# A change to a kernel

A Trainium2 kernel in raw Bass. Each change is traced through the code before it is run; then its result is given, and at the end why.

## The inputs

The reference program's inputs, by name, type and shape:

~~~text
x: float32 [6250, 256]
src: int32 [206250]
dst: int32 [206250]
L0_gnn_W: float32 [256, 256]
L0_gnn_attn_l: float32 [4, 64]
L0_gnn_attn_r: float32 [4, 64]
L0_gnn_bias: float32 [256]
L0_mix_Wq: float32 [256, 256]
L0_mix_bq: float32 [256]
L0_mix_Wk: float32 [256, 256]
L0_mix_bk: float32 [256]
L0_mix_Wv: float32 [256, 256]
L0_mix_bv: float32 [256]
L0_mix_Wo: float32 [256, 256]
L0_mix_bo: float32 [256]
L0_mix_W1: float32 [256, 1024]
L0_mix_b1: float32 [1024]
L0_mix_W2: float32 [1024, 256]
L0_mix_b2: float32 [256]
L0_mix_ln1_g: float32 [256]
L0_mix_ln1_b: float32 [256]
L0_mix_ln2_g: float32 [256]
L0_mix_ln2_b: float32 [256]
L0_ffn_router_w1: float32 [256, 128]
L0_ffn_router_b1: float32 [128]
L0_ffn_router_w2: float32 [128, 6]
L0_ffn_router_b2: float32 [6]
L0_ffn_expert_w1: float32 [6, 256, 256]
L0_ffn_expert_b1: float32 [6, 256]
L0_ffn_expert_w2: float32 [6, 256, 256]
L0_ffn_expert_b2: float32 [6, 256]
L0_ffn_expert_w3: float32 [6, 256, 256]
L0_ffn_expert_b3: float32 [6, 256]
~~~

## The kernel

This version passes the check below. Parts that the changes do not touch are left out, as marked.

~~~python
from contextlib import ExitStack
import concourse.bass as bass
from concourse import mybir
N, D, E, H, HD = 6250, 256, 206250, 4, 64
P = 125
NT = N // P
TE = 128
PAIR = 2
NP = -(-E // (TE * PAIR))
EPAD = NP * PAIR * TE
BATCH = 4
BODY = 4
SLOTS = BATCH * BODY
SB = BATCH // PAIR
ROUNDS = -(-(NP + NT) * PAIR // SLOTS)
CH = -(-(ROUNDS * SLOTS // PAIR + 4) // 128)
ROW = D + H
# ... lines 18 to 21 left out
NE = 6
MT = 2
NJ = NT // MT
EPS = 1e-5
AU = 5
HALF = NP // 2
# ... lines 28 to 35 stand in the diff
    def start(self, base):
        self.base, self.n = base, 0
    def __call__(self, instruction):
# ... lines 39 to 44 stand in the diff
    ALU = mybir.AluOpType
    ACT = mybir.ActivationFunctionType
    AX = mybir.AxisListType.X
    ds = bass.ds
    feat_d = nc.dram_tensor("feat_d", (N, ROW), fp32, kind="Internal").ap()
    xn_d = nc.dram_tensor("xn_d", (N, D), fp32, kind="Internal").ap()
    xT_d = nc.dram_tensor("xT_d", (NT * 128, 2 * P), fp32, kind="Internal").ap()
    base_d = nc.dram_tensor("base_d", (N, D), fp32, kind="Internal").ap()
# ... lines 53 to 55 left out
    ctx, tables, early, mixer, experts = ExitStack(), ExitStack(), ExitStack(), ExitStack(), ExitStack()
    with ctx:
        def sb(name, shape, dt=fp32, where=ctx):
            return where.enter_context(nc.sbuf_tensor(name, shape, dt))
        def sem(name):
            return ctx.enter_context(nc.semaphore(name))
        ident = sb("ident", [128, 128])
        ones = sb("ones", [128, 128])
        zero = sb("zero", [128, ROW])
        iota = sb("iota", [128, P])
# ... lines 66 to 68 left out
        wq = sb("wq", [128, 2, D])
# ... lines 70 to 78 left out
        rows = sb("rows", [128, 9, D])
        BK, BV, BO, B2, G1, E1, G2, E2, GB = range(9)
# ... lines 81 to 87 left out
        dstt = sb("dstt", [128, CH * 128, PAIR])
        blk = sb("blk", [1, CH * 128 + SB], i32)
# ... lines 90 to 96 left out
        below = sb("below", [128, HALF], fp32, tables)
        sg = sb("sg", [128, 2, PAIR * TE], i32, tables)
        dg = sb("dg", [128, 2, PAIR * TE], i32, tables)
        sf = sb("sf", [128, PAIR * TE], fp32, tables)
        df = sb("df", [128, PAIR * TE], fp32, tables)
        lr = sb("lr", [128, 2, D], fp32, tables)
        prod = sb("prod", [128, 2, D], fp32, tables)
# ... lines 104 to 110 stand in the diff
        xn = sb("xn", [P, AU, D], fp32, early)
        xT = sb("xT", [128, AU, 2 * P], fp32, early)
        fe = sb("fe", [P, AU, ROW + H], fp32, early)
# ... lines 114 to 120 left out
        gmax = sb("gmax", [128, 16], fp32, early)
        early.close()
        kb = sb("kb", [P, 2, D], fp32, mixer)
# ... lines 124 to 137 stand in the diff
        zs = sb("zs", [P, 64], fp32, mixer)
        mixer.close()
        mb = sb("mb", [P, MT, D], fp32, experts)
# ... lines 141 to 152 left out
        bank = [ctx.enter_context(nc.psum_tensor(f"bank{i}", [128, 512], fp32)) for i in range(8)]
# ... lines 154 to 183 left out
        s_idx = [sem(f"s_idx{i}") for i in range(BODY)]
        s_g = [sem(f"s_g{i}") for i in range(BODY)]
        s_S = sem("s_S")
        s_st = sem("s_st")
        s_ste = sem("s_ste")
        s_er = sem("s_er")
        s_zch = sem("s_zch")
        s_arg = sem("s_arg")
        s_w = sem("s_w")
        s_msg = sem("s_msg")
        s_sum = sem("s_sum")
        s_acc = sem("s_acc")
# ... lines 196 to 201 left out
        s_ka = [sem(f"s_ka{i}") for i in range(2)]
        s_kch = sem("s_kch")
        s_kv = sem("s_kv")
# ... lines 205 to 210 stand in the diff
        s_qe = sem("s_qe")
        s_qp = sem("s_qp")
        s_pa = sem("s_pa")
        s_at = sem("s_at")
        s_pT = sem("s_pT")
        s_aT = sem("s_aT")
        s_po = sem("s_po")
        s_res = sem("s_res")
# ... lines 219 to 228 stand in the diff
        s_sd2 = sem("s_sd2")
# ... lines 230 to 235 stand in the diff
        m_b = sem("m_b")
        m_em = sem("m_em")
# ... lines 238 to 266 left out
        def settle(engine):
            engine.sem_inc(s_turn, 1)
        @block.sync
        def _(sp):
            with nc.allow_non_contiguous_dma("first destination of each pair, biases by partition"):
                sp.dma_start(first[:, :], dst2[:, 0:1].rearrange("t e -> e t")).then_inc(s_first, 16)
# ... lines 273 to 275 left out
            for to, of in gl:
                sp.dma_start(to, of).then_inc(s_gload, 16)
            def load_x(t, u):
                sp.dma_start(xin[:, u, :], x[ds(t * P, P), :]).then_inc(s_xin[u], 16)
            for u in range(AU):
                load_x(u, u)
            sp.wait_ge(s_tix, 1)
            with nc.allow_non_contiguous_dma("steps from partitions to a row"):
                sp.dma_start(blk_d[0, :].rearrange("(c p) -> p c", p=128), tpi[:, 1, :]).then_inc(s_blk, 16)
            sp.wait_ge(s_blk, 16)
            sp.dma_start(blk[:, SB:], blk_d[:, :]).then_inc(s_blk, 16)
            def store_xn(i, u):
                sp.wait_ge(s_xn, i * AU + u + 1)
                sp.dma_start(xn_d[ds((i * AU + u) * P, P), :], xn[:, u, :]).then_inc(s_xns[u], 16)
# ... lines 290 to 315 left out
            for to, of in wl:
                sp.dma_start(to, of).then_inc(s_wload, 16)
            with nc.allow_non_contiguous_dma("biases by partition"):
                for to, of in nl:
                    sp.dma_start(to, of).then_inc(s_wload, 16)
            for u in range(AU):
                sp.wait_ge(s_xts[u], 32 * (NT // AU))
                sp.wait_ge(s_xns[u], 16 * (NT // AU))
            sp.wait_ge(s_nt, 1)
            with sp.Fori(0, KV_ROUNDS) as i:
                for u in range(2):
                    sp.wait_ge(s_kmm[u], i)
# ... lines 328 to 352 stand in the diff
                sp.dma_start(mb[:, :, :], base_d[ds(j * MT * P, MT * P), :].rearrange("(s p) n -> p s n", p=P)
                             ).then_inc(m_b, 16)
            def store_out(j):
                sp.wait_ge(m_oa, MT * NE * (j + 1))
                sp.dma_start(out[ds(j * MT * P, MT * P), :].rearrange("(s p) n -> p s n", p=P), mx[:, 1, :, :]
# ... lines 358 to 365 left out
            sp.wait_ge(m_st, 16 * NJ)
        @block.gpsimd
        def _(pool):
            pool.memset(ident[:, :], 0.0).then_inc(s_const, 1)
# ... lines 370 to 388 left out
            def gather(bt, k):
                pool.wait_ge(s_idx[bt], k + 1)
                settle(pool)
                for j in range(bt * BATCH, (bt + 1) * BATCH):
                    pool.indirect_dma_start(G[:, j, :], None, feat_d,
                                            bass.IndirectOffsetOnAxis(ap=idx[:, j:j + 1], axis=0)
                                            ).then_inc(s_g[bt], 16)
            for bt in range(BODY):
                gather(bt, 0)
            with pool.Fori(0, ROUNDS - 1) as k:
                for bt in range(BODY):
                    pool.wait_ge(s_sum, SB * (k * BODY + bt + 2))
                    gather(bt, k + 1)
        @block.scalar
        def _(act):
            with act.Fori(0, NT // AU) as i:
                act.wait_ge(s_mv, i + 1)
                act.activation(rstd[:, 0, :], mv[:, :, 1], ACT.Sqrt, bias=eps[0:P, :]).then_inc(s_sd, 1)
                for u in range(AU):
# ... lines 408 to 412 left out
                    act.activation(xT[:, u, :], bank[4 + u % 2][:, 0:2 * P], ACT.Copy).then_inc(s_xte, 1)
                    act.wait_ge(s_xte, t + 1)
                    act.dma_start(xT_d[ds(t * 128, 128), :], xT[:, u, :]).then_inc(s_xts[u], 16)
                    act.wait_ge(s_f, t + 1)
                    act.wait_ge(s_nd, i * AU)
                    act.activation(fe[:, u, :], bank[6 + u % 2][0:P, 0:ROW + H], ACT.Copy).then_inc(s_fe, 1)
                    act.wait_ge(s_fe, t + 1)
                    act.dma_start(feat_d[ds(t * P, P), :], fe[:, u, 0:ROW]).then_inc(s_xts[u], 16)
            def indices(bt, k):
                act.activation(idx[:, bt * BATCH:(bt + 1) * BATCH],
                               srct[:, ds(k * (SLOTS // PAIR) + bt * SB, SB), :].rearrange("p s u -> p (s u)"),
                               ACT.Copy).then_inc(s_idx[bt], 1)
# ... lines 425 to 463 stand in the diff
                act.wait_ge(mean_var, m + 1)
                act.activation(zs[:, column + 2:column + 3], zs[:, column + 1:column + 2], ACT.Sqrt,
# ... lines 466 to 505 stand in the diff
            def row_deviations(j):
                act.wait_ge(m_mv, j + 1)
                act.activation(mw[:, :, 1, 0:1], mw[:, :, 0, 1:2], ACT.Sqrt, bias=eps[0:P, :]).then_inc(m_sd, 1)
            def rows_T(j):
                act.wait_ge(m_fT, j + 1)
                act.wait_ge(m_c, j)
                act.activation(mfT[:, 0, :, :].rearrange("p c n -> p (c n)"), bank[0][:, 0:2 * MT * P],
                               ACT.Copy).then_inc(m_fe, 1)
            def router_hidden(j):
                act.wait_ge(m_r, j + 1)
                act.activation(mrh[:, :], bank[1][:, 0:MT * P], ACT.Relu, bias=rb1c[:, :]).then_inc(m_rr, 1)
            def router_exps(j):
                act.wait_ge(m_lm, j + 1)
                act.activation(mw[:, :, 3, 0:NE], mw[:, :, 2, 0:NE], ACT.Exp).then_inc(m_le, 1)
                act.wait_ge(m_d, j + 1)
                act.activation(mw[:, :, 8, 0:1], mw[:, :, 7, 0:1], ACT.Exp).then_inc(m_de, 1)
            def weights_T(j):
                act.wait_ge(m_wT, j + 1)
                act.wait_ge(m_bb, j)
                act.activation(wtT[:, :, :], bank[2][0:NE, 128:128 + MT * P].rearrange("p (s n) -> p s n", s=MT),
                               ACT.Copy).then_inc(m_we, 1)
            def place(j):
                act.wait_ge(m_fe, j + 1)
                act.wait_ge(m_h1, j * NE)
                act.activation(mfT[:, 1, :, :], mfT[:, 0, :, :], ACT.Copy).then_inc(m_c, 1)
            def relus(j, e, which):
                done, to, at_bank, bias, done_r, read = (
                    (m_h1, h1, 3, eb1c, m_h1r, m_h2) if which == 1 else (m_h2, h2, 4, eb2c, m_h2r, m_o))
                act.wait_ge(done, j * NE + e + 1)
# ... lines 535 to 570 left out
        def _(dve):
# ... lines 572 to 584 left out
            dve.tensor_tensor(pos[:, 0, :], first[:, :], pos[:, 1, :], ALU.add).then_inc(s_pos, 1)
# ... lines 586 to 619 left out
            with dve.Fori(0, NT // AU) as i:
# ... lines 621 to 631 left out
                for u in range(AU):
                    dve.wait_ge(s_xns[u], i * 16)
                    dve.wait_ge(s_xt, i * AU + u)
                    dve.tensor_scalar(xn[:, u, :], xin[:, u, :], mv[:, u, 0:1], rstd[:, 1, u:u + 1],
                                      ALU.subtract, ALU.mult).then_inc(s_xn, 1)
                for u in range(AU):
                    dve.wait_ge(s_fe, i * AU + u + 1)
                    dve.tensor_copy(nodes[:, ds(i * AU + u, 1), :], fe[:, u:u + 1, D:ROW + H]).then_inc(s_nd, 1)
# ... lines 640 to 645 left out
            dve.tensor_scalar(gmax[0:H, 8:8 + H], ident[0:H, 0:H], gmax[0:H, 5:6], None, ALU.mult).then_inc(s_gm, 1)
# ... lines 647 to 657 left out
            nch(dve.tensor_tensor(ntmp[:, 0, :], flat, nodep[:, 0, :], ALU.subtract))
            nch(dve.tensor_copy(nodep[:, 1, :], ntmp[:, 0, :]))
            nch(dve.tensor_tensor(ntmp[:, 1, :], ntmp[:, 0, :], nodep[:, 1, :], ALU.subtract))
            for u in range(AU):
                dve.wait_ge(s_xns[u], 16 * (NT // AU))
# ... lines 663 to 685 stand in the diff
                zch(dve.tensor_tensor(arg[:, 0, :, :], slots[:, :, D:ROW], er[:, :, 0:H], ALU.add))
                zch(dve.scalar_tensor_tensor(out=arg[:, 1, :, :], in0=arg[:, 0, :, :], scalar=0.2,
# ... lines 688 to 705 stand in the diff
                m = i * 2 + u
                dve.wait_ge(s_kmm[u], i + 1)
                dve.wait_ge(s_ka[u], i)
                kch.start(m)
                dve.tensor_tensor(vb[:, u, :, 0:128], bank[4][0:P, D:2 * D].rearrange("p (c n) -> p c n", c=2),
                                  rows[0:P, BV, :].rearrange("p (c n) -> p c n", c=2), ALU.add)
                kch(dve.tensor_tensor(kb[:, u, :], bank[4][0:P, 0:D], rows[0:P, BK, :], ALU.add))
                dve.tensor_scalar(ke[:, u, :], kb[:, u, :], 0.0, None, ALU.min).then_inc(s_km, 1)
            def keys_phi(i, u):
                dve.wait_ge(s_ke, i * 2 + u + 1)
                dve.scalar_tensor_tensor(out=kb[:, u, :], in0=kb[:, u, :], scalar=0.0, in1=ke[:, u, :],
                                         op0=ALU.max, op1=ALU.add).then_inc(s_kp, 1)
# ... lines 718 to 727 stand in the diff
            for c in range(2):
                for h in range(4):
                    hp = slice(32 * h, 32 * h + 32)
                    dve.tensor_copy(kvbd[hp, c, 32 * h:32 * h + 32], bank[5 + c][hp, 32 * h:32 * h + 32])
# ... lines 732 to 749 stand in the diff
                dve.tensor_tensor(at[:, :].rearrange("p (c h d) -> p c h d", c=2, h=H),
# ... lines 751 to 808 stand in the diff
                sums = acc[:, ds(b * ROW, ROW)]
                mc(dve.tensor_scalar(mw[:, s, 9, 0:H], sums[:, D:ROW], 1e-37, None, ALU.max))
                mc(dve.reciprocal(mw[:, s, 9, 0:H], mw[:, s, 9, 0:H]))
                mc(dve.tensor_tensor(mf[:, s, :].rearrange("p (h d) -> p h d", h=H),
                                     sums[:, 0:D].rearrange("p (h d) -> p h d", h=H),
                                     mw[:, s, 9, 0:H].unsqueeze(2).to_broadcast([P, H, HD]), ALU.mult))
                mc(dve.tensor_tensor(mf[:, s, :], mf[:, s, :], rows[0:P, GB, :], ALU.add))
# ... lines 816 to 842 left out
            def route(j):
                dve.wait_ge(m_l, j + 1)
                logits = bank[2][0:P, 0:MT * 8].rearrange("p (s n) -> p s n", s=MT)[:, :, 0:NE]
# ... lines 846 to 848 left out
                dve.tensor_tensor(mw[:, :, 2, 0:NE], mw[:, :, 2, 0:NE],
                                  mw[:, :, 1, 2:3].to_broadcast([P, MT, NE]), ALU.subtract).then_inc(m_lm, 1)
# ... lines 851 to 872 left out
                dve.tensor_tensor(wt[:, 0, :, :], mw[:, :, 11, 0:NE], mw[:, :, 12, 0:NE], ALU.add).then_inc(m_wt, 1)
# ... lines 874 to 882 left out
            def add_expert(j, e):
                for s in range(MT):
# ... lines 885 to 887 left out
                    dve.scalar_tensor_tensor(out=mx[:, 1, s, :], in0=bank[5 + s][0:P, 0:D],
                                             scalar=wt[:, 1, s, e:e + 1], in1=mx[:, 1, s, :],
                                             op0=ALU.mult, op1=ALU.add).then_inc(m_oa, 1)
# ... lines 891 to 916 left out
        def _(pe):
# ... lines 918 to 935 left out
            with pe.Fori(0, NT // AU) as i:
                for u in range(AU):
# ... lines 938 to 952 left out
                    for c in range(2):
                        last = pe.matmul(bank[6 + u % 2][0:P, 0:ROW + H], xT[:, u, c * P:(c + 1) * P], wext[:, c, :],
                                         start=(c == 0), stop=(c == 1))
                    last.then_inc(s_f, 1)
            pe.wait_ge(s_gm, 1)
            pe.transpose(bank[2][0:H, 0:P], gmax[0:P, 0:H], ident[0:P, 0:P]).then_inc(s_gm, 1)
# ... lines 959 to 973 stand in the diff
                                             ST[0:P, par, j * TE:(j + 1) * TE],
# ... lines 975 to 998 stand in the diff
            pe.wait_ge(s_wload, 16 * WLOADS)
            for c in range(2):
                pe.matmul(bank[5 + c][:, 0:129], zero[:, 0:128], zero[:, 0:129], start=True, stop=False)
            def keys_values(i, u):
                pe.wait_ge(s_kx[u], (i + 1) * 16)
                pe.wait_ge(s_km, i * 2 + u)
                for c in range(2):
                    last = pe.matmul(bank[4][0:P, :], xm[:, u, c * P:(c + 1) * P], wkv[:, c, :],
                                     start=(c == 0), stop=(c == 1))
                last.then_inc(s_kmm[u], 1)
            def add_kv(i, u):
                pe.wait_ge(s_kp, i * 2 + u + 1)
                for c in range(2):
                    last = pe.matmul(bank[5 + c][:, 0:129], kb[:, u, c * 128:(c + 1) * 128], vb[:, u, c, :],
# ... lines 1013 to 1045 stand in the diff
                last.then_inc(s_pT, 1)
            def project(m):
                pe.wait_ge(s_aT, m + 1)
                for c in range(2):
                    last = pe.matmul(bank[5][0:P, 0:D], aT[:, c, :], wo[:, c, :], start=(c == 0), stop=(c == 1))
                last.then_inc(s_po, 1)
# ... lines 1052 to 1101 stand in the diff
                for s in range(MT):
                    for c in range(2):
                        last = pe.transpose(bank[0][:, c * MT * P + s * P:c * MT * P + (s + 1) * P],
                                            mf[:, s, c * 128:(c + 1) * 128], ident[0:P, 0:P])
# ... lines 1106 to 1177 left out
            pe.wait_ge(s_os, 16 * NT)
# ... lines 1179 to 1209 left out
~~~

## The check

Each version is built for the chip and then run in the instruction-level simulator with its race detector on. The run must end, and the outputs must be finite and agree with the reference within bounds. A version can fail by a data race, a semaphore race, a deadlock, NaN or inf, wrong values, a read of memory that it has not written, or a refusal by the build. The simulator fills memory that was never written with NaN and refuses most reads of bytes that still belong to an earlier tile. The race detector takes semaphore waits and drains, with what follows from them, as order. Queue order serves between TensorE's matmuls and transposes, except in the row-tile case below; on another engine it does not order a compute instruction's write after an earlier compute instruction's read, whatever the distance. It also counts as data races, when nothing orders them, two engines on one PSUM bank and 32-partition quadrant, reads included; two matmuls from different row tiles of one tiling mode into one bank and quadrant; and two Pool instructions in which different Q7 cores both read or both write the same 16 partitions, the cores being counted from each operand's start partition. A wait on an engine's compute instruction covers its earlier compute instructions. Most reads of SBUF or PSUM bytes last written under another tensor's name are refused, padding included.

## Change 1, to the kernel above

~~~diff
--- before.py
+++ after.py
@@ -28,8 +28,10 @@
 KV_ROUNDS = NT // 2
 WLOADS = 27
 TAB_LINKS = 2 + 1 + 2 * CH + 6 + 8
-ATT_LINKS = 2
-assert N == NT * P and NP == 2 * HALF and NT % AU == 0 and KV_ROUNDS + NT - 1 <= ROUNDS
+BATCHES = ROUNDS * BODY
+DEPTH = 4
+LN_LINKS = 2
+assert N == NT * P and NP == 2 * HALF and NT % AU == 0 and KV_ROUNDS + NT + DEPTH - 1 < ROUNDS and BODY == 4
 class Chain:
     def __init__(self, engine, semaphore):
         self.engine, self.semaphore, self.base, self.n = engine, semaphore, 0, 0
@@ -39,6 +41,9 @@
         self.n += 1
         instruction.then_inc(self.semaphore, 1)
         self.engine.wait_ge(self.semaphore, self.base + self.n)
+def past(engine, semaphore, value):
+    if not isinstance(value, int) or value > 0:
+        engine.wait_ge(semaphore, value)
 def gps_layer(nc, x, src, dst, gW, attn_l, attn_r, gbias, Wq, bq, Wk, bk, Wv, bv, Wo, bo, W1, b1, W2, b2,
               g1, be1, g2, be2, rw1, rb1, rw2, rb2, ew1, eb1, ew2, eb2, ew3, eb3, out):
     fp32, bf16, i32, u32 = mybir.dt.float32, mybir.dt.bfloat16, mybir.dt.int32, mybir.dt.uint32
@@ -104,7 +109,7 @@
         tables.close()
         G = sb("G", [128, SLOTS, ROW])
         idx = sb("idx", [128, SLOTS], i32)
-        S = sb("S", [128, 2, BATCH, P])
+        S = sb("S", [128, BODY, BATCH, P])
         ST = sb("ST", [128, 2, BATCH * TE], bf16)
         arg = sb("arg", [128, 3, BATCH, H])
         xin = sb("xin", [P, AU, D], fp32, early)
@@ -124,14 +129,14 @@
         ke = sb("ke", [P, 2, D], fp32, mixer)
         vb = sb("vb", [P, 2, 2, 128 + 1], fp32, mixer)
         xm = sb("xm", [128, 2, 2 * P], fp32, mixer)
-        xr = sb("xr", [P, 2, D], fp32, mixer)
-        xx = sb("xx", [P, D], fp32, mixer)
+        xr = sb("xr", [P, D], fp32, mixer)
+        xo = sb("xo", [P, 2, D], fp32, mixer)
         qb = sb("qb", [128, 2, P], fp32, mixer)
         qe = sb("qe", [128, 2, P], fp32, mixer)
         at = sb("at", [P, D], fp32, mixer)
         aT = sb("aT", [128, 2, P], fp32, mixer)
         res = sb("res", [P, 2, D], fp32, mixer)
-        y = sb("y", [P, D], fp32, mixer)
+        y = sb("y", [P, 2, D], fp32, mixer)
         yT = sb("yT", [128, 2, P], fp32, mixer)
         hT = sb("hT", [128, 8, P], fp32, mixer)
         ob = sb("ob", [P, D], fp32, mixer)
@@ -205,6 +210,7 @@
         s_kbd = sem("s_kbd")
         s_xm = sem("s_xm")
         s_xr = sem("s_xr")
+        s_xo = sem("s_xo")
         s_pq = sem("s_pq")
         s_qb = sem("s_qb")
         s_qm = sem("s_qm")
@@ -219,10 +225,12 @@
         s_mv1 = sem("s_mv1")
         s_sd1 = sem("s_sd1")
         s_y = sem("s_y")
+        s_yc = sem("s_yc")
         s_fy = sem("s_fy")
         s_yT = sem("s_yT")
         s_fh = sem("s_fh")
         s_h = sem("s_h")
+        s_fa = sem("s_fa")
         s_fw = sem("s_fw")
         s_r2 = sem("s_r2")
         s_mv2 = sem("s_mv2")
@@ -230,6 +238,8 @@
         s_o = sem("s_o")
         s_os = sem("s_os")
         s_lch = sem("s_lch")
+        s_l2ch = sem("s_l2ch")
+        s_och = sem("s_och")
         s_rch = sem("s_rch")
         s_r2ch = sem("s_r2ch")
         s_mch = sem("s_mch")
@@ -328,25 +338,36 @@
                     sp.dma_start(xm[:, u, :], xT_d[ds((i * 2 + u) * 128, 128), :]).then_inc(s_kx[u], 16)
             sp.wait_ge(s_kmm[0], KV_ROUNDS)
             def load_xm(m):
-                sp.wait_ge(s_pq, m)
+                past(sp, s_pq, m)
                 sp.dma_start(xm[:, 0, :], xT_d[ds(m * 128, 128), :]).then_inc(s_xm, 16)
             def load_xr(m):
-                sp.wait_ge(s_res, m)
-                sp.dma_start(xr[:, 0, :], xn_d[ds(m * P, P), :]).then_inc(s_xr, 16)
-                sp.dma_start(xr[:, 1, :], x[ds(m * P, P), :]).then_inc(s_xr, 16)
+                past(sp, s_res, m)
+                sp.dma_start(xr[:, :], xn_d[ds(m * P, P), :]).then_inc(s_xr, 16)
+            def load_xo(m):
+                past(sp, s_o, m)
+                sp.dma_start(xo[:, 0, :], xn_d[ds(m * P, P), :]).then_inc(s_xo, 16)
+                sp.dma_start(xo[:, 1, :], x[ds(m * P, P), :]).then_inc(s_xo, 16)
             def store_base(m):
                 sp.wait_ge(s_o, m + 1)
                 sp.dma_start(base_d[ds(m * P, P), :], ob[:, :]).then_inc(s_os, 16)
             load_xm(0)
             load_xr(0)
+            load_xo(0)
             load_xm(1)
+            load_xm(2)
             load_xr(1)
-            with sp.Fori(0, NT - 2) as i:
-                load_xm(i + 2)
+            load_xm(3)
+            load_xr(2)
+            with sp.Fori(0, NT - 4) as i:
+                load_xm(i + 4)
+                load_xr(i + 3)
                 store_base(i)
-                load_xr(i + 2)
-            store_base(NT - 2)
-            store_base(NT - 1)
+                load_xo(i + 1)
+            load_xr(NT - 1)
+            for m in range(NT - 4, NT):
+                store_base(m)
+                if m + 1 < NT:
+                    load_xo(m + 1)
             sp.wait_ge(s_os, 16 * NT)
             def load_base(j):
                 sp.wait_ge(m_x, j)
@@ -425,39 +446,50 @@
             def transposes_out(n, par):
                 act.wait_ge(s_st, n + 1)
                 act.activation(ST[0:P, par, :], bank[0][0:P, :], ACT.Copy).then_inc(s_ste, 1)
+            def edge_weights(n, bt):
+                act.wait_ge(s_arg, n + 1)
+                act.activation(G[:, bt * BATCH:(bt + 1) * BATCH, D:ROW], arg[:, 2, :, :], ACT.Exp
+                               ).then_inc(s_w, 1)
             act.wait_ge(s_tc, CH)
             for bt in range(BODY):
                 indices(bt, 0)
             transposes_out(0, 0)
-            def edges(k, bt):
+            transposes_out(1, 1)
+            edge_weights(0, 0)
+            indices(0, 1)
+            def edges(k, bt, last=False):
                 n = k * BODY + bt
-                act.wait_ge(s_arg, n + 1)
-                act.activation(G[:, bt * BATCH:(bt + 1) * BATCH, D:ROW], arg[:, 2, :, :], ACT.Exp
-                               ).then_inc(s_w, 1)
-                act.wait_ge(s_er, n)
-                transposes_out(n + 1, (bt + 1) % 2)
-                indices(bt, k + 1)
+                if not last or bt + 2 < BODY:
+                    act.wait_ge(s_er, n + 1)
+                    transposes_out(n + 2, bt % 2)
+                if not last or bt + 1 < BODY:
+                    edge_weights(n + 1, (bt + 1) % BODY)
+                if not last:
+                    indices((bt + 1) % BODY, k + 1 + (bt + 1) // BODY)
             def keys(i, u):
                 act.wait_ge(s_km, i * 2 + u + 1)
                 act.activation(ke[:, u, :], ke[:, u, :], ACT.Exp).then_inc(s_ke, 1)
             with act.Fori(0, KV_ROUNDS) as i:
-                for bt in range(BODY):
-                    edges(i, bt)
-                    if bt < 2:
-                        keys(i, bt)
+                edges(i, 0)
+                keys(i, 0)
+                edges(i, 1)
+                edges(i, 2)
+                keys(i, 1)
+                edges(i, 3)
             act.wait_ge(s_wload, 16 * WLOADS)
             def queries_in(m):
                 act.wait_ge(s_pq, m + 1)
-                act.wait_ge(s_pa, m)
+                past(act, s_pa, m)
                 for c in range(2):
-                    last = act.activation(qb[:, c, :], bank[5][:, c * P:(c + 1) * P], ACT.Identity,
+                    last = act.activation(qb[:, c, :], bank[7][:, c * P:(c + 1) * P], ACT.Identity,
                                           bias=bqc[:, c:c + 1])
                 last.then_inc(s_qb, 1)
+            def queries_exp(m):
                 act.wait_ge(s_qm, m + 1)
                 act.activation(qe[:, :, :], qe[:, :, :], ACT.Exp).then_inc(s_qe, 1)
             def attention_T(m):
                 act.wait_ge(s_pT, m + 1)
-                act.wait_ge(s_po, m)
+                past(act, s_po, m)
                 act.activation(aT[:, :, :].rearrange("p c n -> p (c n)"), bank[4][:, 0:2 * P], ACT.Copy
                                ).then_inc(s_aT, 1)
             def deviation(mean_var, done, m, column):
@@ -466,40 +498,55 @@
                                bias=eps[0:P, :]).then_inc(done, 1)
             def norm_T(m):
                 act.wait_ge(s_fy, m + 1)
-                act.wait_ge(s_fh, m * 2)
+                past(act, s_fh, m * 2)
                 act.activation(yT[:, :, :].rearrange("p c n -> p (c n)"), bank[4][:, 0:2 * P], ACT.Copy
                                ).then_inc(s_yT, 1)
+            def keep_norm(m):
+                act.wait_ge(s_y, m + 1)
+                past(act, s_r2, m)
+                act.activation(y[:, 1, :], y[:, 0, :], ACT.Copy).then_inc(s_yc, 1)
             def hidden(m, half):
                 act.wait_ge(s_fh, m * 2 + half + 1)
-                if half == 0:
-                    act.wait_ge(s_fw, m)
+                past(act, s_fw if half else s_fa, m)
                 for c in range(4):
                     ch = half * 4 + c
                     last = act.activation(hT[:, ch, :], bank[6 + half][:, c * P:(c + 1) * P], ACT.Relu,
                                           bias=b1c[:, ch:ch + 1])
                 last.then_inc(s_h, 1)
-            queries_in(0)
-            attention_T(0)
-            deviation(s_mv1, s_sd1, 0, 16)
-            with act.Fori(0, NT - 1) as i:
-                edges(i + KV_ROUNDS, 0)
-                norm_T(i)
-                queries_in(i + 1)
-                edges(i + KV_ROUNDS, 1)
-                hidden(i, 0)
-                edges(i + KV_ROUNDS, 2)
-                hidden(i, 1)
-                attention_T(i + 1)
-                edges(i + KV_ROUNDS, 3)
-                deviation(s_mv2, s_sd2, i, 24)
-                deviation(s_mv1, s_sd1, i + 1, 16)
-            norm_T(NT - 1)
-            hidden(NT - 1, 0)
-            hidden(NT - 1, 1)
-            deviation(s_mv2, s_sd2, NT - 1, 24)
-            with act.Fori(KV_ROUNDS + NT - 1, ROUNDS) as k:
+            def mixer_round(i, blocks=range(DEPTH)):
+                k = i + KV_ROUNDS
+                edges(k, 0)
+                if 1 in blocks:
+                    attention_T(i - 1)
+                if 2 in blocks:
+                    keep_norm(i - 2)
+                    hidden(i - 2, 0)
+                edges(k, 1)
+                if 0 in blocks:
+                    queries_in(i)
+                if 1 in blocks:
+                    deviation(s_mv1, s_sd1, i - 1, 16)
+                if 3 in blocks:
+                    deviation(s_mv2, s_sd2, i - 3, 24)
+                edges(k, 2)
+                if 0 in blocks:
+                    queries_exp(i)
+                if 2 in blocks:
+                    hidden(i - 2, 1)
+                edges(k, 3)
+                if 1 in blocks:
+                    norm_T(i - 1)
+            for i in range(DEPTH - 1):
+                mixer_round(i, range(i + 1))
+            with act.Fori(DEPTH - 1, NT) as i:
+                mixer_round(i)
+            for i in range(NT, NT + DEPTH - 1):
+                mixer_round(i, range(i - NT + 1, DEPTH))
+            with act.Fori(KV_ROUNDS + NT + DEPTH - 1, ROUNDS - 1) as k:
                 for bt in range(BODY):
                     edges(k, bt)
+            for bt in range(BODY):
+                edges(ROUNDS - 1, bt, last=True)
             def elu_exp(j, s):
                 act.wait_ge(m_em, j * MT + s + 1)
                 act.activation(me[:, s, :], me[:, s, :], ACT.Exp).then_inc(m_ee, 1)
@@ -663,23 +710,24 @@
                 dve.wait_ge(s_xts[u], 32 * (NT // AU))
             dve.tensor_copy(nodep[:, 2, :], ntmp[:, 1, :]).then_inc(s_nt, 1)
             dve.wait_ge(s_nt, 1)
-            def one_hots(n, par, bt_in_table):
-                columns = dstt[:, ds(bt_in_table * SB, SB), :].rearrange("p s u -> p (s u)")
-                dve.tensor_tensor(S[:, par, :, :], iota[:, :].unsqueeze(1).to_broadcast([128, BATCH, P]),
+            def one_hots(n, ring):
+                columns = dstt[:, ds(n * SB, SB), :].rearrange("p s u -> p (s u)")
+                dve.tensor_tensor(S[:, ring, :, :], iota[:, :].unsqueeze(1).to_broadcast([128, BATCH, P]),
                                   columns.unsqueeze(2).to_broadcast([128, BATCH, P]), ALU.is_equal
                                   ).then_inc(s_S, 1)
-            def add_sums(n):
-                for q in range(SB):
-                    b = dve.value_load(blk[0:1, ds(n * SB + q, 1)], min_val=0, max_val=NT)
+            def blocks_of(n):
+                return [dve.value_load(blk[0:1, ds(n * SB + q, 1)], min_val=0, max_val=NT) for q in range(SB)]
+            def add_sums(n, blocks):
+                for q, b in enumerate(blocks):
                     dve.wait_ge(s_sum, n * SB + q + 1)
-                    dve.wait_ge(s_acc, n * SB + q)
+                    if not isinstance(n, int) or n * SB + q > 0:
+                        dve.wait_ge(s_acc, n * SB + q)
                     dve.tensor_tensor(acc[:, ds(b * ROW, ROW)], bank[2 + q][0:P, 0:ROW],
                                       acc[:, ds(b * ROW, ROW)], ALU.add).then_inc(s_acc, 1)
             zch = Chain(dve, s_zch)
-            def edges(k, bt):
-                n = k * BODY + bt
+            def exponents(n, bt, rounds):
                 slots = G[:, bt * BATCH:(bt + 1) * BATCH, :]
-                dve.wait_ge(s_g[bt], (k + 1) * (16 * BATCH))
+                dve.wait_ge(s_g[bt], rounds * (16 * BATCH))
                 dve.wait_ge(s_er, n + 1)
                 er = bank[1][:, 0:BATCH * 2 * H].rearrange("p (j h) -> p j h", j=BATCH)
                 zch.start(n * 2)
@@ -688,18 +736,36 @@
                                              in1=arg[:, 0, :, :], op0=ALU.mult, op1=ALU.max))
                 dve.tensor_tensor(arg[:, 2, :, :], arg[:, 1, :, :], er[:, :, H:2 * H], ALU.subtract
                                   ).then_inc(s_arg, 1)
-                dve.wait_ge(s_sum, n * SB + SB)
-                one_hots(n + 1, (bt + 1) % 2, n + 1)
-                add_sums(n)
+            def messages(n, bt):
+                slots = G[:, bt * BATCH:(bt + 1) * BATCH, :]
                 dve.wait_ge(s_w, n + 1)
                 features = slots[:, :, 0:D].rearrange("p j (h d) -> p j h d", h=H)
                 dve.tensor_tensor(features, features,
                                   slots[:, :, D:ROW].unsqueeze(3).to_broadcast([128, BATCH, H, HD]), ALU.mult
                                   ).then_inc(s_msg, 1)
+            ahead = {}
+            def edges(k, bt, last=False):
+                n = k * BODY + bt
+                if bt == 0:
+                    ahead[0] = blocks_of(n)
+                add_sums(n, ahead[0])
+                more = not last or bt + 1 < BODY
+                if more:
+                    exponents(n + 1, (bt + 1) % BODY, k + 1 + (bt + 1) // BODY)
+                if not last or bt + 3 < BODY:
+                    dve.wait_ge(s_sum, n * SB + SB)
+                    one_hots(n + 3, (bt + 3) % BODY)
+                if bt + 1 < BODY:
+                    ahead[0] = blocks_of(n + 1)
+                if more:
+                    messages(n + 1, (bt + 1) % BODY)
             dve.wait_ge(s_blk, 32)
             dve.wait_ge(s_tc, CH)
-            one_hots(0, 0, 0)
+            for n in range(BODY - 1):
+                one_hots(n, n)
             dve.memset(vb[:, :, :, 128:129], 1.0)
+            exponents(0, 0, 1)
+            messages(0, 0)
             kch = Chain(dve, s_kch)
             dve.wait_ge(s_wload, 16 * WLOADS)
             def keys_in(i, u):
@@ -718,10 +784,10 @@
             with dve.Fori(0, KV_ROUNDS) as i:
                 edges(i, 0)
                 keys_in(i, 0)
+                keys_phi(i, 0)
                 edges(i, 1)
-                keys_phi(i, 0)
+                edges(i, 2)
                 keys_in(i, 1)
-                edges(i, 2)
                 keys_phi(i, 1)
                 edges(i, 3)
             dve.wait_ge(s_kv, 1)
@@ -732,18 +798,19 @@
                     last = dve.tensor_copy(kvbd[hp, c, 128 + h:129 + h], bank[5 + c][hp, 128:129])
             last.then_inc(s_kbd, 1)
             mch = Chain(dve, s_mch)
-            def queries_phi(m):
+            def queries_low(m):
                 dve.wait_ge(s_qb, m + 1)
                 dve.tensor_scalar(qe[:, :, :], qb[:, :, :], 0.0, None, ALU.min).then_inc(s_qm, 1)
+            def queries_phi(m):
                 dve.wait_ge(s_qe, m + 1)
                 dve.scalar_tensor_tensor(out=qb[:, :, :], in0=qb[:, :, :], scalar=0.0, in1=qe[:, :, :],
                                          op0=ALU.max, op1=ALU.add).then_inc(s_qp, 1)
             def attention(m):
                 dve.wait_ge(s_pa, m + 1)
-                dve.wait_ge(s_pT, m)
+                past(dve, s_pT, m)
                 both = bank[5][0:P, 0:2 * (128 + H)].rearrange("p (c n) -> p c n", c=2)
                 z = zs[:, 0:2 * H]
-                mch.start(m * ATT_LINKS)
+                mch.start(m * 2)
                 mch(dve.tensor_scalar(z.rearrange("p (c h) -> p c h", c=2), both[:, :, 128:128 + H], 1e-6, None,
                                       ALU.add))
                 mch(dve.reciprocal(z, z))
@@ -751,58 +818,78 @@
                                   both[:, :, 0:128].rearrange("p c (h d) -> p c h d", h=H),
                                   z.rearrange("p (c h) -> p c h", c=2).unsqueeze(3).to_broadcast([P, 2, H, MD]),
                                   ALU.mult).then_inc(s_at, 1)
-            nln = Chain(dve, s_lch)
-            def norm(r, m, k, column, mean_var, deviated, gain, shift, to):
-                nln.start((m * 2 + k) * 4)
-                nln(dve.bn_stats(zs[:, 32:38], r))
+            rch = [Chain(dve, s_rch), Chain(dve, s_r2ch)]
+            def moments(k, m, bias, column, mean_var):
+                rch[k].start(m * 2)
+                rch[k](dve.tensor_tensor(res[:, k, :], res[:, k, :], rows[0:P, bias, :], ALU.add))
+                rch[k](dve.bn_stats(zs[:, 32 + 8 * k:38 + 8 * k], res[:, k, :]))
                 settle(dve)
-                dve.bn_aggr(zs[:, column:column + 2], zs[:, 32:38]).then_inc(mean_var, 1)
+                dve.bn_aggr(zs[:, column:column + 2], zs[:, 32 + 8 * k:38 + 8 * k]).then_inc(mean_var, 1)
+            nln = [Chain(dve, s_lch), Chain(dve, s_l2ch)]
+            def norm(k, m, column, deviated, gain, shift, to):
                 dve.wait_ge(deviated, m + 1)
-                nln(dve.reciprocal(zs[:, column + 3:column + 4], zs[:, column + 2:column + 3]))
-                nln(dve.tensor_scalar(r, r, zs[:, column:column + 1], zs[:, column + 3:column + 4],
-                                      ALU.subtract, ALU.mult))
-                nln(dve.tensor_tensor(r, r, rows[0:P, gain, :], ALU.mult))
-                return dve.tensor_tensor(to, r, rows[0:P, shift, :], ALU.add)
-            rch = Chain(dve, s_rch)
-            def first_half(m):
+                nln[k].start(m * LN_LINKS)
+                nln[k](dve.reciprocal(zs[:, column + 3:column + 4], zs[:, column + 2:column + 3]))
+                nln[k](dve.scalar_tensor_tensor(out=res[:, k, :], in0=res[:, k, :], scalar=zs[:, column:column + 1],
+                                                in1=rows[0:P, gain, :], op0=ALU.subtract, op1=ALU.mult))
+                return dve.scalar_tensor_tensor(out=to, in0=res[:, k, :], scalar=zs[:, column + 3:column + 4],
+                                                in1=rows[0:P, shift, :], op0=ALU.mult, op1=ALU.add)
+            def first_residual(m):
                 dve.wait_ge(s_po, m + 1)
-                dve.wait_ge(s_xr, (m + 1) * 32)
-                rch.start(m * 2)
-                rch(dve.tensor_tensor(res[:, 0, :], bank[5][0:P, 0:D], xr[:, 0, :], ALU.add))
-                dve.tensor_tensor(xx[:, :], xr[:, 0, :], xr[:, 1, :], ALU.add).then_inc(s_res, 1)
-                rch(dve.tensor_tensor(res[:, 0, :], res[:, 0, :], rows[0:P, BO, :], ALU.add))
-                dve.wait_ge(s_fy, m)
-                norm(res[:, 0, :], m, 0, 16, s_mv1, s_sd1, G1, E1, y[:, :]).then_inc(s_y, 1)
-            r2ch = Chain(dve, s_r2ch)
-            def second_half(m):
+                dve.wait_ge(s_xr, (m + 1) * 16)
+                dve.tensor_tensor(res[:, 0, :], bank[5][0:P, 0:D], xr[:, :], ALU.add).then_inc(s_res, 1)
+                dve.wait_ge(s_res, m + 1)
+                moments(0, m, BO, 16, s_mv1)
+            def first_norm(m):
+                past(dve, s_fy, m)
+                past(dve, s_yc, m)
+                norm(0, m, 16, s_sd1, G1, E1, y[:, 0, :]).then_inc(s_y, 1)
+            def second_residual(m):
                 dve.wait_ge(s_fw, m + 1)
-                dve.wait_ge(s_y, m + 1)
-                dve.tensor_tensor(res[:, 1, :], bank[6][0:P, 0:D], y[:, :], ALU.add).then_inc(s_r2, 1)
+                dve.wait_ge(s_yc, m + 1)
+                dve.tensor_tensor(res[:, 1, :], bank[6][0:P, 0:D], y[:, 1, :], ALU.add).then_inc(s_r2, 1)
                 dve.wait_ge(s_r2, m + 1)
-                r2ch.start(m * 2)
-                r2ch(dve.tensor_tensor(res[:, 1, :], res[:, 1, :], rows[0:P, B2, :], ALU.add))
-                r2ch(norm(res[:, 1, :], m, 1, 24, s_mv2, s_sd2, G2, E2, res[:, 1, :]))
-                dve.wait_ge(s_os, m * 16)
-                dve.wait_ge(s_res, m + 1)
-                dve.tensor_tensor(ob[:, :], res[:, 1, :], xx[:, :], ALU.add).then_inc(s_o, 1)
-                dve.wait_ge(s_o, m + 1)
-            queries_phi(0)
-            attention(0)
-            first_half(0)
-            with dve.Fori(0, NT - 1) as i:
-                edges(i + KV_ROUNDS, 0)
-                queries_phi(i + 1)
-                edges(i + KV_ROUNDS, 1)
-                edges(i + KV_ROUNDS, 2)
-                attention(i + 1)
-                edges(i + KV_ROUNDS, 3)
-                second_half(i)
-                first_half(i + 1)
-            second_half(NT - 1)
-            with dve.Fori(KV_ROUNDS + NT - 1, ROUNDS) as k:
+                moments(1, m, B2, 24, s_mv2)
+            och = Chain(dve, s_och)
+            def result(m):
+                past(dve, s_os, m * 16)
+                och.start(m * 2)
+                och(norm(1, m, 24, s_sd2, G2, E2, ob[:, :]))
+                dve.wait_ge(s_xo, (m + 1) * 32)
+                och(dve.tensor_tensor(ob[:, :], ob[:, :], xo[:, 0, :], ALU.add))
+                dve.tensor_tensor(ob[:, :], ob[:, :], xo[:, 1, :], ALU.add).then_inc(s_o, 1)
+            def mixer_round(i, blocks=range(DEPTH)):
+                k = i + KV_ROUNDS
+                edges(k, 0)
+                edges(k, 1)
+                if 1 in blocks:
+                    first_residual(i - 1)
+                if 0 in blocks:
+                    queries_low(i)
+                edges(k, 2)
+                if 1 in blocks:
+                    first_norm(i - 1)
+                if 3 in blocks:
+                    result(i - 3)
+                if 0 in blocks:
+                    queries_phi(i)
+                edges(k, 3)
+                if 0 in blocks:
+                    attention(i)
+                if 2 in blocks:
+                    second_residual(i - 2)
+            for i in range(DEPTH - 1):
+                mixer_round(i, range(i + 1))
+            with dve.Fori(DEPTH - 1, NT) as i:
+                mixer_round(i)
+            for i in range(NT, NT + DEPTH - 1):
+                mixer_round(i, range(i - NT + 1, DEPTH))
+            with dve.Fori(KV_ROUNDS + NT + DEPTH - 1, ROUNDS - 1) as k:
                 for bt in range(BODY):
                     edges(k, bt)
-            add_sums(ROUNDS * BODY)
+            for bt in range(BODY):
+                edges(ROUNDS - 1, bt, last=True)
+            add_sums(BATCHES, blocks_of(BATCHES))
             mc = Chain(dve, m_ch)
             def graph_rows(j, s):
                 b = j * MT + s
@@ -959,15 +1046,16 @@
             pe.wait_ge(s_gm, 3)
             pe.matmul(bank[2][0:P, 256:256 + H], ones[0:H, 0:P], gmax[0:H, 8:8 + H], start=True, stop=True
                       ).then_inc(s_gm, 1)
-            def transposes(n, par):
+            def transposes(n, ring):
                 pe.wait_ge(s_S, n + 1)
                 for j in range(BATCH):
-                    last = pe.transpose(bank[0][0:P, j * TE:(j + 1) * TE], S[:, par, j, :], ident[:, :])
+                    last = pe.transpose(bank[0][0:P, j * TE:(j + 1) * TE], S[:, ring, j, :], ident[:, :])
                 last.then_inc(s_st, 1)
-            def logits(n, par):
+            def blocks_of(n):
+                return [pe.value_load(blk[0:1, ds((n + 1) * SB + q, 1)], min_val=0, max_val=NT) for q in range(SB)]
+            def logits(n, par, blocks):
                 pe.wait_ge(s_ste, n + 1)
-                for q in range(SB):
-                    b = pe.value_load(blk[0:1, ds((n + 1) * SB + q, 1)], min_val=0, max_val=NT)
+                for q, b in enumerate(blocks):
                     for j in range(q * PAIR, (q + 1) * PAIR):
                         for part in range(3):
                             last = pe.matmul(bank[1][:, j * 2 * H:(j + 1) * 2 * H],
@@ -975,24 +1063,35 @@
                                              nodep[:, part, ds(b * (2 * H), 2 * H)],
                                              start=(part == 0), stop=(part == 2))
                 last.then_inc(s_er, 1)
-            def edges(k, bt):
+            ahead = {}
+            def edges(k, bt, last=False, beside=()):
                 n = k * BODY + bt
-                pe.wait_ge(s_ste, n + 1)
-                transposes(n + 1, (bt + 1) % 2)
+                if not last or bt + 1 < BODY:
+                    if bt == 0:
+                        ahead[0] = blocks_of(n + 1)
+                    pe.wait_ge(s_arg, n + 1)
+                    logits(n + 1, (bt + 1) % 2, ahead[0])
+                if not last or bt + 2 < BODY:
+                    pe.wait_ge(s_ste, n + 2)
+                    transposes(n + 2, (bt + 2) % BODY)
+                for product, *which in beside:
+                    product(*which)
+                if bt + 1 < BODY and (not last or bt + 2 < BODY):
+                    ahead[0] = blocks_of(n + 2)
                 pe.wait_ge(s_msg, n + 1)
                 for q in range(SB):
                     pe.wait_ge(s_acc, n * SB + q + 1)
                     for u in range(PAIR):
                         j = q * PAIR + u
-                        last = pe.matmul(bank[2 + q][0:P, 0:ROW], S[:, bt % 2, j, :], G[:, bt * BATCH + j, :],
+                        done = pe.matmul(bank[2 + q][0:P, 0:ROW], S[:, bt, j, :], G[:, bt * BATCH + j, :],
                                          start=(u == 0), stop=(u == PAIR - 1))
-                    last.then_inc(s_sum, 1)
-                pe.wait_ge(s_arg, n + 1)
-                logits(n + 1, (bt + 1) % 2)
+                    done.then_inc(s_sum, 1)
             pe.wait_ge(s_nt, 1)
             transposes(0, 0)
             pe.wait_ge(s_blk, 32)
-            logits(0, 0)
+            logits(0, 0, blocks_of(0))
+            pe.wait_ge(s_ste, 1)
+            transposes(1, 1)
             for q in range(SB):
                 pe.matmul(bank[2 + q][0:P, 0:ROW], zero[:, 0:P], zero[:, :], start=True, stop=True
                           ).then_inc(s_sum, 1)
@@ -1013,33 +1112,31 @@
                                      start=False, stop=False)
                 last.then_inc(s_ka[u], 1)
             with pe.Fori(0, KV_ROUNDS) as i:
-                edges(i, 0)
-                keys_values(i, 0)
-                edges(i, 1)
-                keys_values(i, 1)
-                edges(i, 2)
-                add_kv(i, 0)
-                edges(i, 3)
-                add_kv(i, 1)
+                edges(i, 0, beside=[(keys_values, i, 0)])
+                edges(i, 1, beside=[(add_kv, i, 0)])
+                edges(i, 2, beside=[(keys_values, i, 1)])
+                edges(i, 3, beside=[(add_kv, i, 1)])
             for c in range(2):
                 last = pe.matmul(bank[5 + c][:, 0:129], zero[:, 0:128], zero[:, 0:129], start=False, stop=True)
             last.then_inc(s_kv, 1)
             def queries(m):
                 pe.wait_ge(s_xm, (m + 1) * 16)
-                pe.wait_ge(s_res, m)
+                past(pe, s_h, m * 2 - 2)
                 for o in range(2):
                     for c in range(2):
-                        last = pe.matmul(bank[5][:, o * P:(o + 1) * P], wq[:, c, o * 128:(o + 1) * 128],
+                        last = pe.matmul(bank[7][:, o * P:(o + 1) * P], wq[:, c, o * 128:(o + 1) * 128],
                                          xm[:, 0, c * P:(c + 1) * P], start=(c == 0), stop=(c == 1))
                 last.then_inc(s_pq, 1)
             def attend(m):
                 pe.wait_ge(s_qp, m + 1)
+                past(pe, s_res, m)
                 for c in range(2):
                     last = pe.matmul(bank[5][0:P, c * (128 + H):(c + 1) * (128 + H)], qb[:, c, :], kvbd[:, c, :],
                                      start=True, stop=True)
                 last.then_inc(s_pa, 1)
             def attention_T(m):
                 pe.wait_ge(s_at, m + 1)
+                past(pe, s_yT, m)
                 for c in range(2):
                     last = pe.transpose(bank[4][:, c * P:(c + 1) * P], at[:, c * 128:(c + 1) * 128],
                                         ident[0:P, 0:P])
@@ -1052,50 +1149,57 @@
             def norm_T(m):
                 pe.wait_ge(s_y, m + 1)
                 for c in range(2):
-                    last = pe.transpose(bank[4][:, c * P:(c + 1) * P], y[:, c * 128:(c + 1) * 128], ident[0:P, 0:P])
+                    last = pe.transpose(bank[4][:, c * P:(c + 1) * P], y[:, 0, c * 128:(c + 1) * 128],
+                                        ident[0:P, 0:P])
                 last.then_inc(s_fy, 1)
-            def hidden(m, half):
+            def hidden(m, half, newest):
                 pe.wait_ge(s_yT, m + 1)
                 if half == 0:
-                    pe.wait_ge(s_r2, m)
-                else:
-                    pe.wait_ge(s_h, m * 2)
+                    past(pe, s_r2, m)
+                elif newest is not None:
+                    pe.wait_ge(s_qb, newest + 1)
                 for c4 in range(4):
                     f = (half * 4 + c4) * 128
                     for c in range(2):
                         last = pe.matmul(bank[6 + half][:, c4 * P:(c4 + 1) * P], w1[:, c, f:f + 128], yT[:, c, :],
                                          start=(c == 0), stop=(c == 1))
                 last.then_inc(s_fh, 1)
-            def second_layer(m):
-                pe.wait_ge(s_h, m * 2 + 2)
-                for f in range(8):
+            def second_layer(m, half):
+                pe.wait_ge(s_h, m * 2 + half + 1)
+                for f in range(half * 4, half * 4 + 4):
                     last = pe.matmul(bank[6][0:P, 0:D], hT[:, f, :], w2[:, f, :], start=(f == 0), stop=(f == 7))
-                last.then_inc(s_fw, 1)
+                last.then_inc(s_fw if half else s_fa, 1)
+            def mixer_round(i, blocks=range(DEPTH)):
+                k = i + KV_ROUNDS
+                beside = [[] for _ in range(BODY)]
+                if 1 in blocks:
+                    beside[0] += [(attention_T, i - 1)]
+                    beside[1] += [(project, i - 1)]
+                if 2 in blocks:
+                    beside[0] += [(hidden, i - 2, 0, None)]
+                    beside[1] += [(second_layer, i - 2, 0)]
+                    beside[2] += [(hidden, i - 2, 1, i if 0 in blocks else None)]
+                if 0 in blocks:
+                    beside[1] = [(queries, i)] + beside[1]
+                    beside[3] += [(attend, i)]
+                if 2 in blocks:
+                    beside[3] += [(second_layer, i - 2, 1)]
+                if 1 in blocks:
+                    beside[3] += [(norm_T, i - 1)]
+                for bt in range(BODY):
+                    edges(k, bt, beside=beside[bt])
             pe.wait_ge(s_kbd, 1)
-            queries(0)
-            attend(0)
-            attention_T(0)
-            project(0)
-            with pe.Fori(0, NT - 1) as i:
-                edges(i + KV_ROUNDS, 0)
-                norm_T(i)
-                queries(i + 1)
-                edges(i + KV_ROUNDS, 1)
-                hidden(i, 0)
-                attend(i + 1)
-                edges(i + KV_ROUNDS, 2)
-                hidden(i, 1)
-                attention_T(i + 1)
-                edges(i + KV_ROUNDS, 3)
-                second_layer(i)
-                project(i + 1)
-            norm_T(NT - 1)
-            hidden(NT - 1, 0)
-            hidden(NT - 1, 1)
-            second_layer(NT - 1)
-            with pe.Fori(KV_ROUNDS + NT - 1, ROUNDS) as k:
+            for i in range(DEPTH - 1):
+                mixer_round(i, range(i + 1))
+            with pe.Fori(DEPTH - 1, NT) as i:
+                mixer_round(i)
+            for i in range(NT, NT + DEPTH - 1):
+                mixer_round(i, range(i - NT + 1, DEPTH))
+            with pe.Fori(KV_ROUNDS + NT + DEPTH - 1, ROUNDS - 1) as k:
                 for bt in range(BODY):
                     edges(k, bt)
+            for bt in range(BODY):
+                edges(ROUNDS - 1, bt, last=True)
             def rows_T(j):
                 pe.wait_ge(m_f, j + 1)
                 pe.wait_ge(m_fe, j)
~~~

### Trace

1. Hunks in order.
   - Constants: `BATCHES`, `DEPTH = 4`, `LN_LINKS`, and a new assert.
   - Helper `past` skips a wait on an int of 0 or less.
   - Buffers: `S` goes from 2 to 4 rings; `xr` halves, `xx` goes, `xo` is added, `y` doubles.
   - Semaphores: `s_xo`, `s_yc`, `s_fa`, `s_l2ch`, `s_och` are added.
   - SP: mixer loads and stores are re-paced.
   - ACT: edge stages move one or two batches ahead; there is a four-block mixer round.
   - DVE: `exponents`/`messages` run one batch ahead, one-hots three ahead; residual and norm are split.
   - PE: logits and transposes come first, products sit in `beside`, queries move from bank 5 to bank 7, and the second layer is split in two.

2. Constants. NT = 50, KV_ROUNDS = 25, NP = 806, ROUNDS = ceil(856·2/16) = 107, BATCHES = 428. The assert asks 25+50+3 = 78 < 107, which holds. CH = 7, so `blk` has 898 entries; the highest read, `blocks_of(428)`, takes 856 and 857. Bounds hold.

3. Space. `S` grows by 2·4·125·4 = 4000 bytes. The mixer set changes by −1024 (`xr`), −1024 (`xx`), +2048 (`xo`), +1024 (`y`), or +1024 bytes. The total cannot be formed from the printed lines.

4. Does the edge pipeline start? DVE builds one-hots 0 to 2 (`s_S` = 3). PE runs transposes(0), logits(0) after `s_ste` 1, then transposes(1). ACT copies both, and `edge_weights(0, 0)` waits `s_arg` 1. DVE `exponents(0, 0, 1)` waits `s_g[0]` 64 and `s_er` 1, then `messages(0, 0)` waits `s_w` 1. Every producer precedes its waiter.

5. Steady batch n. PE logits(n+1) waits `s_arg` n+1, so DVE has left bank 1, and `s_ste` n+2. transposes(n+2) waits `s_ste` n+2, so ACT has left bank 0, and `s_S` n+3, supplied by DVE batch n−1. ACT overwrites `ST[n%2]` only after `s_er` n+1. One-hots(n+3) reuse the ring of n−1, and `s_sum` n·2+2 counts the two zero products plus sums 0 to n−1. The ring is free.

6. Could `idx` be rewritten under a live gather? ACT writes the next indices of slot bt+1 after `s_arg` n+2, and DVE gave that after `s_g` of the same slot. `arg[:, 2]` is rewritten only after `s_w` n+1. Both close.

7. Tail of the edges. The last round stops transposes after bt 1, logits after bt 2 and one-hots after bt 0. Final sums reach `s_sum` 858, and `add_sums(428)` waits 857 and 858. `ahead` on PE holds blocks n+2 for the next batch, and on DVE blocks n+1. They match their users.

8. Key rounds. PE `keys_values(i, 0)` sits in batch 0, and DVE `keys_in` then `keys_phi` follow DVE batch 0. ACT `keys(i, 0)` has only ACT batch 0 ahead of it in the round, whose `s_st` comes from transposes issued before `beside`. PE `add_kv(i, 0)` waits `s_kp` 2i+1 in batch 1, and DVE reaches it before its own batch 1. Half 1 repeats this with batches 2 and 3. No cycle.

9. Mixer round 0. PE batch 1 runs `queries(0)`: `past(pe, s_h, m * 2 - 2)` has −2 and is skipped. ACT `queries_in(0)`, DVE `queries_low(0)`, ACT `queries_exp(0)`, DVE `queries_phi(0)`, PE `attend(0)` and DVE `attention(0)` follow in order. The round ends.

10. Round 1. PE `attention_T(0)` and ACT's copy come in batch 0. In batch 1, `queries(1)` has a value of 0 and is skipped, then `project(0)` waits `s_aT` 1. DVE `first_residual(0)` waits `s_po` 1 and `s_xr` 16, both available. `first_norm(0)`, PE `norm_T(0)` and ACT `norm_T(0)` close the round with `s_yT` = 1. SP's `load_xm(1)` waited `s_pq` 1, from round 0. Bank 5 is guarded by `past(pe, s_res, m)` and bank 4 by `past(pe, s_yT, m)`.

11. Round 2, blocks 0, 1, 2. The lists become:
    - batch 0: `attention_T(1)`, `hidden(0, 0)`;
    - batch 1: `queries(2)`, `project(1)`, `second_layer(0, 0)`;
    - batch 2: `hidden(0, 1, 2)`.

    What can meet the wait in `queries(2)`? `past(pe, s_h, m * 2 - 2)` gives 2, a positive int, so PE waits for `s_h` ≥ 2.

12. Who increments `s_h`? Only ACT's `hidden`, through `last.then_inc(s_h, 1)` once per half. `hidden(0, 0)` makes it 1. The second increment comes from ACT `hidden(0, 1)`, which begins with `act.wait_ge(s_fh, m * 2 + half + 1)`, that is `s_fh` ≥ 2.

13. Who raises `s_fh` to 2? PE `hidden` ends with `last.then_inc(s_fh, 1)`. The first is `hidden(0, 0)` in batch 0; the second is `hidden(0, 1, 2)` in batch 2. PE is in order and stands in batch 1 at `queries(2)`, so the matmuls that raise `s_fh` to 2 are never issued. PE waits for ACT, and ACT waits for PE.

14. Could the count be offset by something else? Step 9's skipped waits add nothing, and no other printed line increments `s_h`. The last half-1 hidden layer before `queries(m)` is block m−3, which leaves `s_h` at 2m−4. The value 2m−2 belongs to block m−2, half 1, placed later in the same round. The cycle holds for every m ≥ 2, and m = 2 meets it on every schedule.

15. Other places, briefly. `hidden(…, 1)` waits `s_qb` newest+1 before reusing bank 7, which would be sound. `second_layer` half 0 waits `s_h` 2m+1, so ACT has left bank 6, then half 1 continues with `start` false. `result` waits `s_os` and `s_xo` 32(m+1), and its first load stands ahead of every mixer wait that SP makes. The new norm reads a `[P, 1]` scalar and SBUF tensors starting at partition 0, as VectorE takes. None of these fails earlier.

16. Weighing. The edge pipeline and rounds 0 and 1 show no unordered access. The certain fault is PE's wait for `s_h` ≥ 2 in round 2, before its own half-1 hidden product. The forecast is a standstill in mixer round 2. The space total remains the one open item that could fail earlier.

Verdict before the run: it deadlocks (chance of passing: 3 in 100).

### Result

The version deadlocked.

~~~text
DeadlockException: Deadlock detected!
simulate(): machine quiescent with 40 timeline(s) still parked — deadlock:
  Core 0: PE waits for ACT, ACT waits for PE.
  The program has branches, so an instruction said to be still to come may never run.
  Core 0: PE is stuck at I-6142 (Matmult, kernel.py:1127): s_h (Sem195) is 1 and must be >= 2. ACT I-925 (Activation, kernel.py:513) would add 1, but comes 14 instructions after I-908, where ACT is stuc
~~~

## Trying a fix

Steps 12 to 14 found this: PE's stuck I-6142 is `queries(2)` wanting `s_h` at 2 while it is 1, and ACT's I-925 at line 513 is `hidden(0, 1)`. The message is cut at ACT's wait. The bound must be step 14's 2m-4, block m-3's second half.

~~~diff
--- before.py
+++ after.py
@@ -1122,5 +1122,5 @@
             def queries(m):
                 pe.wait_ge(s_xm, (m + 1) * 16)
-                past(pe, s_h, m * 2 - 2)
+                past(pe, s_h, m * 2 - 4)
                 for o in range(2):
                     for c in range(2):
~~~

In round 2 the value is 0 and skipped; bank 7 has held no hidden layer yet. From m = 3 the count 2m-4 comes from the previous round, and `second_layer(m-3, 1)` already waits for it, so neither a cycle nor a bank race remains here. The `s_qb` wait in `hidden` still guards the other direction. Later rounds and the drain were hidden by the deadlock; their printed waits recount without a cycle, which favours a pass. Chance of passing: 84 in 100.

The patched version passed the check.

The run confirms that round 2 and the later rounds end with correct outputs; on a chip the patched version was not run. The patch cures the fault and gives up nothing of the change. "The bound must be step 14's 2m-4" is too strong: `second_layer(m-3, 1)` already has PE wait for that count, so a smaller bound, or no wait there, would order bank 7 too. No other printed place has the slip.

## Why change 1 failed

A wait can end only if the increments it counts do not depend on instructions behind it on the same engine; the code's counts and program order decide this. Before the change `queries` wrote bank 5 behind `s_res`, and of the mixer's products only those of `hidden` used bank 7. A chip would hang too (not run): the Trainium skill's page on debugging hangs names unsatisfiable semaphore waits as a cause.

The trace in hindsight. The forecast of a standstill in mixer round 2 was right. Steps 11 to 14 decided it, and they hold.

Steps 12 and 13 close the cycle through the `s_fh` wait, which would indeed hold the increment back. The message puts ACT 14 instructions before I-925, so it stops before that wait, likely at `queries_in(2)`, which waits for `s_pq` ≥ 3 from the product that PE is holding back.

The space total left open in steps 3 and 16 is settled: the version was built and ran. The later uses in step 15 are borne out in the simulator by the patched version, which keeps those lines.

To carry over. When a change to a software pipeline moves a product to another buffer or another place in the round, find the last use of the buffer ahead of it and see that a wait, there or earlier on the engine, covers that use. Then check, from the first trip where the wait is not skipped, that no increment it needs depends on an instruction behind the waiter on its own engine, even through another engine.
